# Folding the closing layernorm and residual into the last feed-forward group, with reordered table loads in the Q/K phase

A Trainium2 kernel in raw Bass, reviewed for correctness before it was run.

## The reference

~~~python
import numpy as np
import jax
import jax.numpy as jnp
def _softmax(x, axis=-1):
    return jax.nn.softmax(x, axis=axis)
def _gelu(x):
    return jax.nn.gelu(x, approximate=True)
def _silu(x):
    return jax.nn.silu(x)
def _sigmoid(x):
    return jax.nn.sigmoid(x)
def _layernorm(x, axis=-1, eps=1e-05):
    m = jnp.mean(x, axis=axis, keepdims=True)
    v = jnp.var(x, axis=axis, keepdims=True)
    return (x - m) / jnp.sqrt(v + eps)
def _scatter_add(tgt, idx, src, axis=0):
    return tgt.at[idx].add(src)
def _segment_sum(src, seg, n):
    return jax.ops.segment_sum(src, seg, n)
kernel_name = 'mk_sandwich_d1_jaxref_r4_0d2776'
def setup_inputs(seed: int=0):
    np.random.seed(seed)
    _w = jnp.asarray
    def _L0_attn_setup():
        import jax, jax.numpy as jnp
        import numpy as np
        EMBED = 1024
        HEADS = 16
        HEAD_DIM = EMBED // HEADS
        ROT = 64
        B, S = (1, 512)
        MASK_VAL = -1000000000.0
        def _rotate_every_two(x):
            r = jnp.stack((x[..., 1::2], x[..., ::2]), axis=-1)
            return r.reshape(x.shape)
        def _fixed_pos_embedding(seq_len, rot_dim):
            inv_freq = 1.0 / 10000.0 ** (jnp.arange(0, rot_dim, 2, dtype=jnp.float32) / rot_dim)
            t = jnp.arange(seq_len, dtype=jnp.float32)
            sinusoid = jnp.einsum('i,j->ij', t, inv_freq)
            return (jnp.sin(sinusoid), jnp.cos(sinusoid))
        def _apply_rotary(x, sin, cos):
            sin = jnp.repeat(sin[None, :, None, :], 2, axis=3)
            cos = jnp.repeat(cos[None, :, None, :], 2, axis=3)
            return x * cos + _rotate_every_two(x) * sin
        key = jax.random.key(seed)
        ks = jax.random.split(key, 5)
        sc = 0.02
        return {'hidden_states': jax.random.normal(ks[0], (B, S, EMBED), jnp.float32), 'Wq': jax.random.normal(ks[1], (EMBED, EMBED), jnp.float32) * sc, 'Wk': jax.random.normal(ks[2], (EMBED, EMBED), jnp.float32) * sc, 'Wv': jax.random.normal(ks[3], (EMBED, EMBED), jnp.float32) * sc, 'Wo': jax.random.normal(ks[4], (EMBED, EMBED), jnp.float32) * sc}
    _L0_attn_in = _L0_attn_setup()
    def _L0_ffn_setup():
        import jax, jax.numpy as jnp
        import numpy as np
        NF4 = jnp.array([-1.0, -0.6961928009986877, -0.5250730514526367, -0.39491748809814453, -0.28444138169288635, -0.18477343022823334, -0.09105003625154495, 0.0, 0.07958029955625534, 0.16093020141124725, 0.24611230194568634, 0.33791524171829224, 0.44070982933044434, 0.5626170039176941, 0.7229568362236023, 1.0], dtype=jnp.float32)
        BLOCK = 64
        def dequant_nf4(codes, scales):
            out_dim, in_dim = codes.shape
            vals = NF4[codes].reshape(out_dim, in_dim // BLOCK, BLOCK)
            return (vals * scales[:, :, None]).reshape(out_dim, in_dim)
        key = jax.random.key(seed)
        ks = jax.random.split(key, 7)
        H, I = (1024, 2752)
        B, S = (4, 512)
        return {'x': jax.random.normal(ks[0], (B, S, H), dtype=jnp.float32), 'gate_codes': jax.random.randint(ks[1], (I, H), 0, 16, dtype=jnp.int32), 'gate_scales': jax.random.uniform(ks[2], (I, H // BLOCK), dtype=jnp.float32) * 0.02, 'up_codes': jax.random.randint(ks[3], (I, H), 0, 16, dtype=jnp.int32), 'up_scales': jax.random.uniform(ks[4], (I, H // BLOCK), dtype=jnp.float32) * 0.02, 'down_codes': jax.random.randint(ks[5], (H, I), 0, 16, dtype=jnp.int32), 'down_scales': jax.random.uniform(ks[6], (H, I // BLOCK), dtype=jnp.float32) * 0.02}
    _L0_ffn_in = _L0_ffn_setup()
    _d = {'L0_attn_hidden_states': _L0_attn_in['hidden_states'], 'L0_attn_Wq': _L0_attn_in['Wq'], 'L0_attn_Wk': _L0_attn_in['Wk'], 'L0_attn_Wv': _L0_attn_in['Wv'], 'L0_attn_Wo': _L0_attn_in['Wo'], 'L0_ffn_gate_codes': _L0_ffn_in['gate_codes'], 'L0_ffn_gate_scales': _L0_ffn_in['gate_scales'], 'L0_ffn_up_codes': _L0_ffn_in['up_codes'], 'L0_ffn_up_scales': _L0_ffn_in['up_scales'], 'L0_ffn_down_codes': _L0_ffn_in['down_codes'], 'L0_ffn_down_scales': _L0_ffn_in['down_scales']}
    _x0 = _d['L0_attn_hidden_states']
    _d['L0_attn_hidden_states'] = jax.random.normal(jax.random.fold_in(jax.random.key(seed), 1), (1, 2048, 1024), dtype=_x0.dtype)
    del _x0
    return _d
def reference(L0_attn_hidden_states, L0_attn_Wq, L0_attn_Wk, L0_attn_Wv, L0_attn_Wo, L0_ffn_gate_codes, L0_ffn_gate_scales, L0_ffn_up_codes, L0_ffn_up_scales, L0_ffn_down_codes, L0_ffn_down_scales):
    def _L0_attn_ref(hidden_states, Wq, Wk, Wv, Wo):
        import jax, jax.numpy as jnp
        import numpy as np
        EMBED = 1024
        HEADS = 16
        HEAD_DIM = EMBED // HEADS
        ROT = 64
        B, S = (1, 512)
        MASK_VAL = -1000000000.0
        def _rotate_every_two(x):
            r = jnp.stack((x[..., 1::2], x[..., ::2]), axis=-1)
            return r.reshape(x.shape)
        def _fixed_pos_embedding(seq_len, rot_dim):
            inv_freq = 1.0 / 10000.0 ** (jnp.arange(0, rot_dim, 2, dtype=jnp.float32) / rot_dim)
            t = jnp.arange(seq_len, dtype=jnp.float32)
            sinusoid = jnp.einsum('i,j->ij', t, inv_freq)
            return (jnp.sin(sinusoid), jnp.cos(sinusoid))
        def _apply_rotary(x, sin, cos):
            sin = jnp.repeat(sin[None, :, None, :], 2, axis=3)
            cos = jnp.repeat(cos[None, :, None, :], 2, axis=3)
            return x * cos + _rotate_every_two(x) * sin
        b, s, e = hidden_states.shape
        q = (hidden_states @ Wq).reshape(b, s, HEADS, HEAD_DIM)
        k = (hidden_states @ Wk).reshape(b, s, HEADS, HEAD_DIM)
        v = (hidden_states @ Wv).reshape(b, s, HEADS, HEAD_DIM)
        sin, cos = _fixed_pos_embedding(s, ROT)
        q = jnp.concatenate([_apply_rotary(q[..., :ROT], sin, cos), q[..., ROT:]], axis=-1)
        k = jnp.concatenate([_apply_rotary(k[..., :ROT], sin, cos), k[..., ROT:]], axis=-1)
        q = q.transpose(0, 2, 1, 3)
        k = k.transpose(0, 2, 1, 3)
        v = v.transpose(0, 2, 1, 3)
        logits = jnp.einsum('bhqd,bhkd->bhqk', q, k)
        causal = jnp.tril(jnp.ones((s, s), dtype=bool))[None, None]
        logits = jnp.where(causal, logits, MASK_VAL)
        logits = logits / jnp.sqrt(jnp.float32(HEAD_DIM))
        attn = jax.nn.softmax(logits, axis=-1)
        out = jnp.einsum('bhqk,bhkd->bhqd', attn, v)
        out = out.transpose(0, 2, 1, 3).reshape(b, s, e)
        return out @ Wo
    def _L0_ffn_ref(x, gate_codes, gate_scales, up_codes, up_scales, down_codes, down_scales):
        import jax, jax.numpy as jnp
        import numpy as np
        NF4 = jnp.array([-1.0, -0.6961928009986877, -0.5250730514526367, -0.39491748809814453, -0.28444138169288635, -0.18477343022823334, -0.09105003625154495, 0.0, 0.07958029955625534, 0.16093020141124725, 0.24611230194568634, 0.33791524171829224, 0.44070982933044434, 0.5626170039176941, 0.7229568362236023, 1.0], dtype=jnp.float32)
        BLOCK = 64
        def dequant_nf4(codes, scales):
            out_dim, in_dim = codes.shape
            vals = NF4[codes].reshape(out_dim, in_dim // BLOCK, BLOCK)
            return (vals * scales[:, :, None]).reshape(out_dim, in_dim)
        Wg = dequant_nf4(gate_codes, gate_scales)
        Wu = dequant_nf4(up_codes, up_scales)
        Wd = dequant_nf4(down_codes, down_scales)
        gate = jnp.einsum('bsh,ih->bsi', x, Wg)
        up = jnp.einsum('bsh,ih->bsi', x, Wu)
        inter = jax.nn.silu(gate) * up
        return jnp.einsum('bsi,hi->bsh', inter, Wd)
    x = L0_attn_hidden_states
    x = x + _layernorm(_L0_attn_ref(_layernorm(x, axis=-1), L0_attn_Wq, L0_attn_Wk, L0_attn_Wv, L0_attn_Wo), axis=-1)
    x = x + _layernorm(_L0_ffn_ref(_layernorm(x, axis=-1), L0_ffn_gate_codes, L0_ffn_gate_scales, L0_ffn_up_codes, L0_ffn_up_scales, L0_ffn_down_codes, L0_ffn_down_scales), axis=-1)
    return x
_drawn_inputs = setup_inputs
def setup_inputs(seed=0):
    import zlib
    import numpy as np
    out = dict(_drawn_inputs(seed))
    spreads = {}
    factors = {}
    for name, (base, spread) in spreads.items():
        noise = np.random.default_rng([zlib.crc32(name.encode()), seed]).standard_normal(out[name].shape)
        drawn = base * np.exp(spread * noise) if base else spread * noise
        out[name] = jnp.asarray(drawn.astype(out[name].dtype))
    for name, factor in factors.items():
        out[name] = (out[name] * factor).astype(out[name].dtype)
    return out
~~~

## The kernel before

This version passed the check below.

Parts that the change does not touch are left out, as marked.

~~~python
from contextlib import ExitStack
import numpy as np
import concourse.bass as bass
from concourse import mybir
from concourse.alu_op_type import AluOpType as ALU
F32 = mybir.dt.float32
F16 = mybir.dt.float16
BF16 = mybir.dt.bfloat16
I32 = mybir.dt.int32
U32 = mybir.dt.uint32
ACT = mybir.ActivationFunctionType
AX_X = mybir.AxisListType.X
P = 128
S = 2048
E = 1024
HEADS = 16
D = E // HEADS
HALF = D // 2
I = 2752
BLOCK = 64
ST = S // P
KT = E // P
CH = 512
SC = S // CH
GW = 2 * P
NG = -(-I // GW)
IP = NG * GW
UNITS = KT * GW // CH
EPS = 1e-5
H_SCALE = 2.0 ** 10
W_SCALE = 2.0 ** 14
QKV_DOWN = 2.0 ** -20
P_SCALE = 2.0 ** 15
MASKED = -(2.0 ** 100)
# ... lines 35 to 38 left out
ZERO_CODE = 7
# ... lines 40 to 51 left out
BELOW = [nf4_line(0, 0), nf4_line(1, 2), nf4_line(3, 4), nf4_line(5, 6)]
ABOVE = [nf4_line(8, 9), nf4_line(10, 11), nf4_line(12, 13), nf4_line(14, 15)]
class Signal:
    def __init__(self, sem, credit=0):
        self.sem, self.credit = sem, credit
    def give(self, eng):
        eng.sem_inc(self.sem, self.credit)
    def done(self, eng, item):
        eng.wait_ge(self.sem, item + 1 + self.credit)
    def room(self, eng, item):
        eng.wait_ge(self.sem, item + 1)
class Loads:
    def __init__(self, sems, n=1):
        self.sems, self.n = sems, n
    def done(self, eng, slot, use):
        eng.wait_ge(self.sems[slot], (use + 1) * (16 * self.n))
class Step:
    def __init__(self, u, turn=None):
        self.u, self.turn = u, turn
    def has(self, k, n):
        return self.turn is not None or 0 <= self.u + k < n
    def item(self, k):
        return self.u + k if self.turn is None else self.turn * 2 + (self.u + k)
    def use(self, k):
        return (self.u + k) // 2 if self.turn is None else self.turn + (self.u + k) // 2
    def slot(self, k):
        return (self.u + k) % 2
def pipeline(eng, step, before, after, n):
    lo = after + after % 2
    hi = n - before - before % 2
# ... lines 82 to 100 left out
def build(nc, x, wq, wk, wv, wo, cos, sin, codes, scales, scales_flat, out):
    ctx = ExitStack()
    with ctx:
        def sb(name, shape, dt, c=ctx):
            return c.enter_context(nc.sbuf_tensor(name, shape, dt))
        def ps(name, shape, dt, c):
            return c.enter_context(nc.psum_tensor(name, shape, dt))
        def sem(name):
            return ctx.enter_context(nc.semaphore(name))
        def signal(name, credit=0):
            return Signal(sem(name), credit)
        def loads(name, slots=1, n=1):
            return Loads([sem(f"{name}{i}") for i in range(slots)], n)
        qk_dram = nc.dram_tensor("qk_pairs", (2, HEADS, 2, D, S), F16, kind="Internal").ap()
        x1_dram = nc.dram_tensor("x1_rows", (S, E), F32, kind="Internal").ap()
# ... lines 116 to 136 left out
        Q_, K_, O_, V_, G_, U_, D_ = range(7)
# ... lines 138 to 167 left out
        with nc.Block() as block:
            @block.sync
            def _(sp):
                wv_v = wv.rearrange("(k p) n -> p k n", p=P)
                for m in range(3):
                    sp.dma_start(flat[:, m, :], scales_flat[m]).then_inc(d_flat.sems[0], 16)
                for k in range(KT):
                    sp.dma_start(wv_f32[:, k, :], wv_v[:, k, :]).then_inc(d_wv.sems[k], 16)
            @block.gpsimd
            def _(pool):
# ... lines 178 to 218 left out
            def _(a):
                s_fac0.done(a, 0)
                for k in range(KT):
                    a.activation(wv_pair[:, 0, k, :], wv_f32[:, k, :], ACT.Copy,
                                 scale=col(wfac, V_)).then_inc(s_wvhi.sem, 1)
        c0.close()
        def layernorm_stats(v, chain, parts, st, variance):
            for n, part in enumerate(parts):
                chain.link(v.bn_stats(st[:, 6 * n:6 * n + 6], part))
            chain.stop()
            v.bn_aggr(st[:, 12:14], st[:, 0:12]).then_inc(variance.sem, 1)
        def inverse_root(pool, st, own, root, i):
            pool.tensor_tensor(st[:, 13:14], st[:, 13:14], eps[:, :], ALU.add).then_inc(own.sem, 1)
            own.done(pool, i)
            pool.tensor_tensor(st[:, 14:15], st[:, 13:14], minus_half[:, :], ALU.pow).then_inc(root.sem, 1)
# ... lines 234 to 258 left out
        with nc.Block() as block:
# ... lines 260 to 263 left out
            def _(sp):
                def step(i, it, u):
                    s_h.room(sp, i)
                    sp.dma_start(xt[:, u, :], x_tiles[bass.ds(i, 1)].rearrange("a p e -> p (a e)")
                                 ).then_inc(d_x.sems[u], 16)
                    s_wm.room(sp, i)
                    for m in range(3):
                        sp.dma_start(wst[:, u, m, :], w_parts[m][bass.ds(i, 1)].rearrange("a p e -> p (a e)")
                                     ).then_inc(d_ws.sems[u], 16)
                with sp.Fori(0, ST // 2) as it:
                    for u in range(2):
# ... lines 275 to 303 left out
            def _(a):
# ... lines 305 to 307 left out
                def v_hi(i, u):
                    s_V.done(a, i)
                    a.activation(v_rows[:, bass.ds(i, 1), :, 0:D].rearrange("p a h d -> p (a h) d"),
                                 vp[:, u, :, :].rearrange("p n (h d) -> p (n h) d", d=D), ACT.Copy,
                                 scale=QKV_DOWN).then_inc(s_vhi.sem, 1)
                hi(0, 0)
                with a.Fori(0, ST // 2 - 1) as it:
# ... lines 315 to 321 left out
            def _(v):
                for s in (s_h, s_wm, s_tlo, s_vlo):
                    s.give(v)
                def rows(i, it, u):
                    chain = Chain(v, s_c1, i * CHAIN1)
                    d_x.done(v, u, it)
# ... lines 328 to 381 left out
        cos_sb = sb("cos_sb", [P, S], F32, c2)
        sin_sb = sb("sin_sb", [P, S], F32, c2)
        wt = sb("wt", [P, 2, KT, P], F32, c2)
        wt_pair = sb("wt_pair", [P, 2, 2, KT, P], F16, c2)
        swap = sb("swap", [P, 2, CH], F32, c2)
        rot = sb("rot", [P, 2, 2, CH], F32, c2)
        r_pair = sb("r_pair", [P, 2, 2, S], F16, c2)
        pq = ps("pq", [P, SC, CH], F32, c2)
        d_tab = loads("d_tab", 1, 2)
        d_wt = loads("d_wt", 2)
        d_qk = loads("d_qk", 2, 8)
        s_wthi = signal("s_wthi")
        s_wtlo = signal("s_wtlo", 2)
        s_pq = signal("s_pq", 2 * SC)
        s_sw = signal("s_sw")
        s_t1 = signal("s_t1", SC)
        s_t2 = signal("s_t2", 2)
        s_r = signal("s_r")
        s_rhi = signal("s_rhi", 2)
        s_rlo = signal("s_rlo", 2)
        JT = 2 * KT
        with nc.Block() as block:
            @block.sync
            def _(sp):
                sp.dma_start(cos_sb[:, :], cos).then_inc(d_tab.sems[0], 16)
                sp.dma_start(sin_sb[:, :], sin).then_inc(d_tab.sems[0], 16)
                for u in range(2):
                    sp.sem_inc(d_qk.sems[u], 16 * 8)
                def load(t, u):
                    s_wtlo.room(sp, t * 2 + u)
                    w = (wq, wk)[u]
                    sp.dma_start(wt[:, u, :, :], w[bass.ds(t, 1)].rearrange("a p (k c) -> p (a k) c", c=P)
                                 ).then_inc(d_wt.sems[u], 16)
                def store(t, u):
                    s_rlo.done(sp, (t * 2 + u) * SC + SC - 1)
                    for part in range(2):
                        for odd in range(2):
                            for h in range(2):
                                r0 = (odd * 2 + h) * HALF
                                sp.dma_start(
                                    qk_dram[u, bass.ds(t * 2 + h, 1), part, odd * HALF:(odd + 1) * HALF, :]
                                    .rearrange("a r s -> (a r) s"),
                                    r_pair[r0:r0 + HALF, u, part, :]).then_inc(d_qk.sems[u], 16)
                load(0, 0)
                load(0, 1)
                with sp.Fori(0, KT - 1) as t:
                    for u in range(2):
                        load(t + 1, u)
                        store(t, u)
                for u in range(2):
                    store(KT - 1, u)
                for u in range(2):
                    d_qk.done(sp, u, KT)
            @block.tensor
            def _(pe):
                s_pq.give(pe)
                with pe.Fori(0, KT) as t:
                    for u in range(2):
                        j = t * 2 + u
                        s_wtlo.done(pe, j)
                        for c in range(SC):
                            s_t1.room(pe, j * SC + c)
                            for k in range(KT):
                                for a, b in ((0, 0), (0, 1), (1, 0)):
                                    mm = pe.matmul(pq[:, c, :], wt_pair[:, u, a, k, :],
                                                   hT[:, b, k, c * CH:(c + 1) * CH],
                                                   start=(k == 0 and a == b), stop=(k == KT - 1 and a == 1))
                            mm.then_inc(s_pq.sem, 1)
            @block.scalar
            def _(a):
                s_rhi.give(a)
                def weights(t, u):
                    d_wt.done(a, u, t)
                    s_pq.room(a, (t * 2 + u) * SC + SC - 1)
                    a.activation(wt_pair[:, u, 0, :, :], wt[:, u, :, :], ACT.Copy,
                                 scale=col(wfac, (Q_, K_)[u])).then_inc(s_wthi.sem, 1)
                def swaps(t, u, c):
                    n = (t * 2 + u) * SC + c
# ... lines 460 to 463 left out
                def hi(t, u, c):
# ... lines 465 to 467 left out
                    a.activation(r_pair[:, u, 0, c * CH:(c + 1) * CH], rot[:, c % 2, 0, :], ACT.Copy,
                                 scale=QKV_DOWN).then_inc(s_rhi.sem, 1)
                def tile(t, u, last):
                    for c in range(SC):
                        swaps(t, u, c)
# ... lines 473 to 482 left out
            def _(v):
# ... lines 484 to 486 left out
                def weights(t, u):
                    s_wthi.done(v, t * 2 + u)
                    v.scalar_tensor_tensor(out=wt_pair[:, u, 1, :, :], in0=wt[:, u, :, :],
                                           scalar=col(wfac, (Q_, K_)[u]), in1=wt_pair[:, u, 0, :, :],
                                           op0=ALU.mult, op1=ALU.subtract).then_inc(s_wtlo.sem, 1)
                def tile(t, u, last):
                    for c in range(SC):
                        n = (t * 2 + u) * SC + c
# ... lines 495 to 505 left out
                        v.tensor_tensor(rot[:, c % 2, 0, :], rot[:, c % 2, 0, :], rot[:, c % 2, 1, :],
                                        ALU.add).then_inc(s_r.sem, 1)
                        s_rhi.done(v, n)
                        v.scalar_tensor_tensor(out=r_pair[:, u, 1, tok], in0=rot[:, c % 2, 0, :],
# ... lines 510 to 522 left out
        NT, NCH = len(tiles), sum(chunks)
        S_RING, P_RING, T_RING, PT_RING = 5, 8, 2, 4
# ... lines 525 to 528 left out
        LAG_EXP, LAG_T, LAG_PV = 4, 6, 8
        def slots(eng, slot):
            def look(t, z, last):
                def at(lag):
                    g0 = z - lag
# ... lines 534 to 568 left out
        with nc.Block() as block:
# ... lines 570 to 633 left out
            def _(a):
# ... lines 635 to 645 left out
                def hi(t, g0, g):
# ... lines 647 to 649 left out
                    a.activation(pt_pair[:, g0 % PT_RING, 0, 0:w * P], tp3[:, g0 % T_RING, 0:w * P],
                                 ACT.Copy, scale=P_SCALE).then_inc(s_pthi.sem, 1)
                def p_v_lo(t, g0, g):
                    m, c = place[g0]
# ... lines 654 to 663 left out
            def _(v):
# ... lines 665 to 681 left out
                def lo(t, g0, g):
                    w = width(*place[g0])
                    s_pthi.done(v, g)
                    v.scalar_tensor_tensor(out=pt_pair[:, g0 % PT_RING, 1, 0:w * P],
                                           in0=tp3[:, g0 % T_RING, 0:w * P], scalar=P_SCALE,
                                           in1=pt_pair[:, g0 % PT_RING, 0, 0:w * P], op0=ALU.mult,
                                           op1=ALU.subtract).then_inc(s_ptlo.sem, 1)
                def output(t, g0, g):
                    m, c = place[g0]
                    u, qt = tiles[m]
                    if c == chunks[m] - 1:
                        s_olo.done(v, t * NT + m)
                        o_at = o_rows[:, qt, bass.ds((t * 2 + u) * D, D)]
                        v.tensor_tensor(o_at, op[:, 0:D], o_lo[:, m % 2, :], ALU.add).then_inc(s_o.sem, 1)
                def slot(at):
                    for lag, stage in ((0, maximum), (LAG_T, lo), (LAG_PV, output)):
# ... lines 698 to 738 left out
        CHAIN4 = 8
        def scaled_variance(v, st, n, variance):
            v.tensor_scalar(st[:, 13:14], st[:, 13:14], col(coef, n), col(coef, n), ALU.mult, ALU.mult
                            ).then_inc(variance.sem, 1)
        def norm_scale(v, chain, st, n):
            chain.link(v.tensor_scalar(st[:, 14:15], st[:, 14:15], col(coef, n), None, ALU.mult))
            chain.wait()
            return v.tensor_scalar(st[:, 15:16], st[:, 12:13], st[:, 14:15], -1.0, ALU.mult, ALU.mult)
        with nc.Block() as block:
            @block.sync
            def _(sp):
# ... lines 750 to 752 left out
                for k in range(KT):
                    s_wolo.room(sp, k)
                    sp.dma_start(xres[:, k % 2, :], wo_v[:, k, :]).then_inc(d_wo.sems[k % 2], 16)
                s_wolo.done(sp, KT - 1)
                def load(st):
# ... lines 758 to 760 left out
                    sp.dma_start(xres[:, u, :], x_tiles[bass.ds(i, 1)].rearrange("a p e -> p (a e)")
                                 ).then_inc(d_xr.sems[u], 16)
                def step(st):
                    if st.has(-1, ST):
                        i, u = st.item(-1), st.slot(-1)
                        s_x1.done(sp, i)
                        sp.dma_start(x1_dram[bass.ds(i * P, P), :], xres[:, u, :]).then_inc(d_x1.sems[u], 16)
                    if st.has(1, ST):
                        load(st)
# ... lines 770 to 781 left out
            def _(pe):
                for s in (s_t4, s_mm, s_t5):
                    s.give(pe)
                s_wolo.done(pe, KT - 1)
                def step(st):
                    if st.has(1, ST):
                        i = st.item(1)
# ... lines 789 to 813 left out
            def _(a):
                s_ap.give(a)
                for k in range(KT):
                    d_wo.done(a, k % 2, k // 2)
                    a.activation(wo_pair[:, 0, k, :], xres[:, k % 2, :], ACT.Copy,
                                 scale=col(wfac, O_)).then_inc(s_wohi.sem, 1)
                def step(st):
                    if st.has(-2, ST):
                        i = st.item(-2)
# ... lines 823 to 830 left out
                    if st.has(-1, ST):
# ... lines 832 to 834 left out
                        a.activation(at[:, u, :], ap4[:, u, :, :].rearrange("p n c -> p (n c)"), ACT.Identity,
                                     bias=st4[:, u, 15:16], scale=st4[:, u, 14:15]).then_inc(s_ap.sem, 1)
                pipeline(a, step, 2, 2, ST)
            @block.vector
            def _(v):
# ... lines 840 to 853 left out
                start = chain.at
                def step(st):
                    if st.has(-2, ST):
                        i = st.item(-2)
# ... lines 858 to 872 left out
                    if st.has(-1, ST):
# ... lines 874 to 880 left out
                        s_root4.done(v, i)
                        norm_scale(v, chain, s1, 1).then_inc(s_rs.sem, 1)
                        d_xr.done(v, u, st.use(-1))
                        s_ap.done(v, i)
                        v.tensor_tensor(xres[:, u, :], xres[:, u, :], at[:, u, :], ALU.add).then_inc(s_x1.sem, 1)
                        s_x1.done(v, i)
                        layernorm_stats(v, chain, (xres[:, u, 0:CH], xres[:, u, CH:E]), s2, s_var5)
# ... lines 888 to 904 left out
        line = sb("line", [P, 4, CH], F32, c5)
        below = sb("below", [P, 2, CH], F32, c5)
        above = sb("above", [P, CH], F32, c5)
        gp = ps("gp", [P, 2, 2, CH], F32, c5)
        yp = ps("yp", [P, 4, CH], F32, c5)
        offsets = sb("offsets", [P, 9], F32, c5)
        d_st = loads("d_st", 2, 3)
        s_off = signal("s_off")
        s_c7 = signal("s_c7", 2)
        s_L = signal("s_L", 1)
        s_use = signal("s_use", 6)
        s_nf = signal("s_nf")
        s_w = signal("s_w", 2)
        s_whi = signal("s_whi")
        s_wlo = signal("s_wlo")
        s_g = signal("s_g")
        s_u = signal("s_u", 1)
        s_sg = signal("s_sg")
        s_it = signal("s_it", 2)
        s_ihi = signal("s_ihi")
        s_ilo = signal("s_ilo", 2)
        s_y = signal("s_y", 16)
        s_add = signal("s_add", 4)
        s_z = signal("s_z")
        LEAD = 2 * UNITS
        PER = 3 * UNITS
        EVS = 2 * SC
        ADDS = 8 * SC
        LINE_ROOM = [-2, -2, -1, 0, 1, 1, 2, 3]
        def group_events(last):
            ev = []
            r = e = 0
            for c in range(SC):
                for _ in range(2):
                    ev += [("DQ", r), ("EV", e)]
                    r, e = r + 1, e + 1
                if c:
                    ev.append(("ADD", c - 1, r))
                    r += 1
            ev.append(("ADD", SC - 1, r))
            if last:
                ev = [("ADD", x[1], None) if x[0] == "ADD" and x[2] >= UNITS else x for x in ev
                      if not (x[0] == "DQ" and x[1] >= UNITS)]
            return ev
        def unit_place(r, par):
            m, q = divmod(r, UNITS)
# ... lines 951 to 954 left out
        def groups(eng, body):
            with eng.Fori(0, (NG - 1) // 2) as it:
                for par in range(2):
                    body(it * 2 + par, par, False)
            body(NG - 1, (NG - 1) % 2, True)
        assert NG % 2 == 1 and LEAD % 2 == 0 and PER % 2 == 0
        with nc.Block() as block:
            @block.sync
            def _(sp):
                def load(n, slot, m, g, q):
                    s_c7.room(sp, n)
                    s_w.room(sp, n)
                    cols = slice(q * CH, (q + 1) * CH)
                    sp.dma_start(cst[:, slot, :], codes[m][bass.ds(g, 1), :, cols].rearrange("a p c -> p (a c)")
                                 ).then_inc(d_st.sems[slot], 16)
                    for half in range(2):
                        sp.dma_start(sst[half * BLOCK:(half + 1) * BLOCK, slot, :],
                                     scales[m][bass.ds(g, 1), half, cols].to_broadcast([BLOCK, CH])
                                     ).then_inc(d_st.sems[slot], 16)
                for n in range(LEAD):
                    load(n, n % 2, n // UNITS, 0, n % UNITS)
                def body(g, par, last):
                    for r in range(UNITS if last else PER):
                        m, _, _, q = unit_place(r, par)
                        load(g * PER + (LEAD + r), r % 2, m, g if r < UNITS else g + 1, q)
                groups(sp, body)
            @block.gpsimd
            def _(pool):
                pool.memset(y_rows[:, :, :], 0.0).then_inc(s_z.sem, 1)
            @block.tensor
            def _(pe):
                s_u.give(pe)
                s_y.give(pe)
                def body(g, par, last):
                    def gate_up(c):
                        tok = slice(c * CH, (c + 1) * CH)
                        for t in range(2):
                            e = c * 2 + t
                            s_it.room(pe, g * EVS + e)
                            for m, s in ((0, s_g), (1, s_u)):
                                for k in range(KT):
                                    col0 = k * GW + t * P
                                    for a, b in ((0, 0), (0, 1), (1, 0)):
                                        mm = pe.matmul(gp[:, e % 2, m, :], wgu[:, par, m, a, col0:col0 + P],
                                                       xnT[:, b, k, tok], start=(k == 0 and a == b),
                                                       stop=(k == KT - 1 and a == 1))
                                mm.then_inc(s.sem, 1)
                    def down(c):
                        s_ilo.done(pe, g * EVS + (c * 2 + 1))
                        for j in range(SC):
                            for n in range(2):
                                d = c * 8 + j * 2 + n
                                s_add.room(pe, g * ADDS + d)
                                for t in range(2):
                                    for a, b in ((0, 0), (0, 1), (1, 0)):
# ... lines 1010 to 1023 left out
            def _(a):
# ... lines 1025 to 1028 left out
                def flush():
                    while pending:
                        pending.pop(0)()
                def dequantise(n, slot, use, m, hi_out, free):
                    d_st.done(a, slot, use)
                    s_L.done(a, n * 8 + (-1))
# ... lines 1035 to 1037 left out
                    for k, (slope, _) in enumerate(BELOW + ABOVE):
                        if k == 4:
                            flush()
                        a.wait_ge(s_use.sem, n * 6 + (6 + LINE_ROOM[k]))
                        a.activation(line[:, k % 4, :], code7[:, :], ACT.Identity, scale=slope,
                                     bias=offsets[:, k:k + 1]).then_inc(s_L.sem, 1)
                    def hi():
                        s_w.done(a, n)
# ... lines 1046 to 1052 left out
                def body(g, par, last):
                    for ev in group_events(last):
                        r = ev[2] if ev[0] == "ADD" else ev[1] if ev[0] == "DQ" else None
                        if r is not None:
                            m, hi_out, _, _ = unit_place(r, par)
                            free = ((lambda: s_y.done(a, g * ADDS + (-1))) if r < UNITS
                                    else (lambda: s_u.done(a, g * EVS + (-1))))
                            dequantise(g * PER + (LEAD + r), r % 2, g * (PER // 2) + ((LEAD + r) // 2), m,
                                       hi_out, free)
                        if ev[0] == "EV":
                            e = ev[1]
                            s_g.done(a, g * EVS + e)
                            s_ilo.room(a, g * EVS + e)
                            a.activation(sg[:, e % 2, :], gp[:, e % 2, 0, :], ACT.Silu, scale=col(coef, 2)
                                         ).then_inc(s_sg.sem, 1)
                            flush()
                            def hi(e=e):
                                s_it.done(a, g * EVS + e)
                                s_y.room(a, g * ADDS + (e // 2 * 8 + 7))
                                a.activation(inter[:, e // 2 % 2, 0, e % 2, :], sg[:, e % 2, :], ACT.Copy
                                             ).then_inc(s_ihi.sem, 1)
                            pending.append(hi)
                        if r is None and ev[0] == "ADD":
                            flush()
                    flush()
                flush()
                groups(a, body)
            @block.vector
            def _(v):
                for s in (s_use, s_w, s_it, s_ilo, s_add):
                    s.give(v)
                for k, (_, offset) in enumerate(BELOW + ABOVE):
                    v.memset(offsets[:, k:k + 1], offset)
                v.memset(offsets[:, 8:9], -float(ZERO_CODE)).then_inc(s_off.sem, 1)
                s_z.done(v, 0)
                pending = []
                def flush():
                    while pending:
                        pending.pop(0)()
                def dequantise(n, slot, m, lo_out, hi_out, beside=()):
                    beside = list(beside)
                    b = below[:, slot, :]
                    def first(out, k, op):
                        s_L.done(v, n * 8 + (k + 1))
                        v.scalar_tensor_tensor(out=out, in0=line[:, k % 4, :], scalar=0.0,
                                               in1=line[:, (k + 1) % 4, :], op0=op, op1=op).then_inc(s_use.sem, 1)
                    def more(out, k, op):
                        s_L.done(v, n * 8 + k)
                        v.wait_ge(s_use.sem, n * 6 + (6 + {2: 1, 3: 2, 6: 4, 7: 5}[k]))
                        v.tensor_tensor(out, out, line[:, k % 4, :], op).then_inc(s_use.sem, 1)
                    def total():
                        v.wait_ge(s_use.sem, n * 6 + 12)
                        v.tensor_tensor(b, b, above[:, :], ALU.add).then_inc(s_nf.sem, 1)
                    def scale():
                        s_nf.done(v, n)
                        v.tensor_tensor(b, b, sst[:, slot, :], ALU.mult).then_inc(s_w.sem, 1)
                    ops = [lambda: first(b, 0, ALU.min), lambda: more(b, 2, ALU.min), lambda: more(b, 3, ALU.min),
                           lambda: first(above[:, :], 4, ALU.max), lambda: more(above[:, :], 6, ALU.max),
# ... lines 1111 to 1127 left out
                def body(g, par, last):
                    def add(c, k):
                        d = c * 8 + k
                        j, n = divmod(k, 2)
                        y_at = y_rows[:, c * SC + j, n * CH:(n + 1) * CH]
                        s_y.done(v, g * ADDS + d)
                        s_add.room(v, g * ADDS + d)
                        v.tensor_tensor(y_at, yp[:, d % 4, :], y_at, ALU.add).then_inc(s_add.sem, 1)
                    for ev in group_events(last):
                        r = ev[2] if ev[0] == "ADD" else ev[1] if ev[0] == "DQ" else None
                        adds = [lambda k=k, c=ev[1]: add(c, k) for k in range(8)] if ev[0] == "ADD" else []
                        if r is not None:
                            m, hi_out, lo_out, _ = unit_place(r, par)
                            dequantise(g * PER + (LEAD + r), r % 2, m, lo_out, hi_out, adds)
                        elif adds:
                            flush()
                            for f in adds:
                                f()
                        if ev[0] == "EV":
                            e = ev[1]
                            s_sg.done(v, g * EVS + e)
                            s_u.done(v, g * EVS + e)
                            v.scalar_tensor_tensor(out=sg[:, e % 2, :], in0=gp[:, e % 2, 1, :],
                                                   scalar=col(coef, 3), in1=sg[:, e % 2, :], op0=ALU.mult,
                                                   op1=ALU.mult).then_inc(s_it.sem, 1)
                            flush()
                            def lo(e=e):
                                s_ihi.done(v, g * EVS + e)
                                v.tensor_tensor(inter[:, e // 2 % 2, 1, e % 2, :], sg[:, e % 2, :],
                                                inter[:, e // 2 % 2, 0, e % 2, :], ALU.subtract
                                                ).then_inc(s_ilo.sem, 1)
                            pending.append(lo)
                    flush()
                groups(v, body)
        c5.close()
        c6 = ctx.enter_context(ExitStack())
        x1t = sb("x1t", [P, 2, E], F32, c6)
        yn = sb("yn", [P, 2, E], F32, c6)
        st6 = sb("st6", [P, 2, 16], F32, c6)
        d_x1l = loads("d_x1l", 2)
        d_out = loads("d_out", 2)
        s_c6 = sem("s_c6")
        s_raw6 = signal("s_raw6")
        s_var6 = signal("s_var6")
        s_eps6 = signal("s_eps6")
        s_root6 = signal("s_root6")
        s_rs6 = signal("s_rs6")
        s_yn = signal("s_yn", 2)
        s_out = signal("s_out", 2)
        CHAIN6 = 4
        with nc.Block() as block:
            out_tiles = out.rearrange("(t p) e -> t p e", p=P)
            x1_tiles = x1_dram.rearrange("(t p) e -> t p e", p=P)
            @block.sync
            def _(sp):
                for u in range(2):
                    sp.sem_inc(d_out.sems[u], 16)
                def step(st):
                    if st.has(1, ST):
                        i, u = st.item(1), st.slot(1)
                        d_out.done(sp, u, st.use(1))
                        sp.dma_start(x1t[:, u, :], x1_tiles[bass.ds(i, 1)].rearrange("a p e -> p (a e)")
                                     ).then_inc(d_x1l.sems[u], 16)
                    if st.has(0, ST):
                        i, u = st.item(0), st.slot(0)
                        s_out.done(sp, i)
                        sp.dma_start(out_tiles[bass.ds(i, 1)].rearrange("a p e -> p (a e)"), x1t[:, u, :]
                                     ).then_inc(d_out.sems[u], 16)
                pipeline(sp, step, 2, 2, ST)
                for u in range(2):
                    d_out.done(sp, u, ST // 2)
            @block.gpsimd
            def _(pool):
                with pool.Fori(0, ST // 2) as it:
                    for u in range(2):
                        s_var6.done(pool, it * 2 + u)
                        inverse_root(pool, st6[:, u, :], s_eps6, s_root6, it * 2 + u)
            @block.scalar
            def _(a):
                s_yn.give(a)
                def step(st):
                    if st.has(0, ST):
                        i, u = st.item(0), st.slot(0)
                        s_rs6.done(a, i)
                        s_out.room(a, i)
                        a.activation(yn[:, u, :], y_rows[:, bass.ds(i, 1), :].rearrange("p a e -> p (a e)"),
                                     ACT.Identity, bias=st6[:, u, 15:16], scale=st6[:, u, 14:15]
                                     ).then_inc(s_yn.sem, 1)
                pipeline(a, step, 2, 2, ST)
            @block.vector
            def _(v):
                s_out.give(v)
                def step(st):
                    if st.has(1, ST):
                        i, u = st.item(1), st.slot(1)
                        chain = Chain(v, s_c6, i * CHAIN6)
                        s_yn.room(v, i)
                        y = y_rows[:, bass.ds(i, 1), :].rearrange("p a e -> p (a e)")
                        layernorm_stats(v, chain, (y[:, 0:CH], y[:, CH:E]), st6[:, u, :], s_raw6)
                        s_raw6.done(v, i)
                        scaled_variance(v, st6[:, u, :], 4, s_var6)
                        s_root6.done(v, i)
                        norm_scale(v, chain, st6[:, u, :], 4).then_inc(s_rs6.sem, 1)
                    if st.has(0, ST):
                        i, u = st.item(0), st.slot(0)
                        d_x1l.done(v, u, st.use(0))
                        s_yn.done(v, i)
                        v.tensor_tensor(x1t[:, u, :], x1t[:, u, :], yn[:, u, :], ALU.add
                                        ).then_inc(s_out.sem, 1)
                pipeline(v, step, 2, 2, ST)
        c6.close()
def kernel(**inputs):
    import concourse.bacc as bacc
    from concourse.bass_utils import run_bass_kernel_spmd
    x = np.ascontiguousarray(inputs["L0_attn_hidden_states"]).reshape(S, E)
    order = [h * D + 2 * i + odd for t in range(KT) for odd in range(2) for h in (2 * t, 2 * t + 1)
             for i in range(HALF)]
    def tiled(w):
        w = np.ascontiguousarray(w)[:, order].reshape(KT, P, KT, P)
        return np.ascontiguousarray(w.transpose(2, 1, 0, 3)).reshape(KT, P, E)
    inv_freq = (1.0 / np.float32(10000.0) ** (np.arange(0, D, 2, dtype=np.float32) / np.float32(D))
                ).astype(np.float32)
    angle = np.arange(S, dtype=np.float32)[:, None] * inv_freq[None, :]
    cos = np.ascontiguousarray(np.tile(np.cos(angle.astype(np.float64)).astype(np.float32).T, (4, 1)))
    sin = np.ascontiguousarray(np.tile(np.sin(angle.astype(np.float64)).astype(np.float32).T, (4, 1)))
    def padded(a, axis, n):
        widths = [(0, 0), (0, 0)]
        widths[axis] = (0, n - a.shape[axis])
        return np.pad(np.ascontiguousarray(a), widths)
    arrays = {"x": x, "wq": tiled(inputs["L0_attn_Wq"]), "wk": tiled(inputs["L0_attn_Wk"]),
              "wv": np.ascontiguousarray(inputs["L0_attn_Wv"]), "wo": np.ascontiguousarray(inputs["L0_attn_Wo"]),
              "cos": cos, "sin": sin}
    for name in ("gate", "up"):
        c = padded(inputs[f"L0_ffn_{name}_codes"], 0, IP).T.reshape(KT, P, NG, GW)
# ... lines 1262 to 1272 left out
    t = {k: nc.dram_tensor(f"in_{k}", a.shape, mybir.dt.from_np(a.dtype), kind="ExternalInput").ap()
         for k, a in arrays.items()}
    out = nc.dram_tensor("out_0", (S, E), F32, kind="ExternalOutput").ap()
# ... lines 1276 to 1282 left out
~~~

## The change

The final layernorm, residual add and store used to run in a block of their own after the feed-forward block. This version runs them inside that block: once the last group has summed a chunk of four row tiles, those rows are normalised and sent out while the tensor engine works on the next chunk. The row buffers `x1t` and `yn` are an F32 view of the half of `wgu` that the last group does not use. The rotary tables are loaded after the first weight tile, and the vector engine waits for the `y_rows` memset later, so that both phases start sooner.

~~~diff
--- before.py
+++ after.py
@@ -402,10 +402,8 @@
         JT = 2 * KT
         with nc.Block() as block:
             @block.sync
             def _(sp):
-                sp.dma_start(cos_sb[:, :], cos).then_inc(d_tab.sems[0], 16)
-                sp.dma_start(sin_sb[:, :], sin).then_inc(d_tab.sems[0], 16)
                 for u in range(2):
                     sp.sem_inc(d_qk.sems[u], 16 * 8)
                 def load(t, u):
                     s_wtlo.room(sp, t * 2 + u)
@@ -422,8 +420,10 @@
                                     qk_dram[u, bass.ds(t * 2 + h, 1), part, odd * HALF:(odd + 1) * HALF, :]
                                     .rearrange("a r s -> (a r) s"),
                                     r_pair[r0:r0 + HALF, u, part, :]).then_inc(d_qk.sems[u], 16)
                 load(0, 0)
+                sp.dma_start(cos_sb[:, :], cos).then_inc(d_tab.sems[0], 16)
+                sp.dma_start(sin_sb[:, :], sin).then_inc(d_tab.sems[0], 16)
                 load(0, 1)
                 with sp.Fori(0, KT - 1) as t:
                     for u in range(2):
                         load(t + 1, u)
@@ -925,8 +925,25 @@
         s_ilo = signal("s_ilo", 2)
         s_y = signal("s_y", 16)
         s_add = signal("s_add", 4)
         s_z = signal("s_z")
+        late = wgu[:, NG % 2, :, :, :].rearrange("p m a c -> p (m a c)").bitcast(F32).rearrange(
+            "p (b u e) -> p b u e", b=2, u=2)
+        x1t, yn = late[:, 0], late[:, 1]
+        st6 = sb("st6", [P, 2, 16], F32, c5)
+        d_x1l = loads("d_x1l", 2)
+        d_out = loads("d_out", 2)
+        s_c6 = sem("s_c6")
+        s_raw6 = signal("s_raw6")
+        s_var6 = signal("s_var6")
+        s_eps6 = signal("s_eps6")
+        s_root6 = signal("s_root6")
+        s_rs6 = signal("s_rs6")
+        s_yn = signal("s_yn", 2)
+        s_out = signal("s_out", 2)
+        CHAIN6 = 4
+        out_tiles = out.rearrange("(t p) e -> t p e", p=P)
+        x1_tiles = x1_dram.rearrange("(t p) e -> t p e", p=P)
         LEAD = 2 * UNITS
         PER = 3 * UNITS
         EVS = 2 * SC
         ADDS = 8 * SC
@@ -977,11 +994,32 @@
                     for r in range(UNITS if last else PER):
                         m, _, _, q = unit_place(r, par)
                         load(g * PER + (LEAD + r), r % 2, m, g if r < UNITS else g + 1, q)
                 groups(sp, body)
+                for u in range(2):
+                    sp.sem_inc(d_out.sems[u], 16)
+                s_u.done(sp, (NG - 1) * EVS - 1)
+                def rows(st):
+                    if st.has(1, ST):
+                        i, u = st.item(1), st.slot(1)
+                        d_out.done(sp, u, st.use(1))
+                        sp.dma_start(x1t[:, u, :], x1_tiles[bass.ds(i, 1)].rearrange("a p e -> p (a e)")
+                                     ).then_inc(d_x1l.sems[u], 16)
+                    if st.has(0, ST):
+                        i, u = st.item(0), st.slot(0)
+                        s_out.done(sp, i)
+                        sp.dma_start(out_tiles[bass.ds(i, 1)].rearrange("a p e -> p (a e)"), x1t[:, u, :]
+                                     ).then_inc(d_out.sems[u], 16)
+                pipeline(sp, rows, 2, 2, ST)
+                for u in range(2):
+                    d_out.done(sp, u, ST // 2)
             @block.gpsimd
             def _(pool):
                 pool.memset(y_rows[:, :, :], 0.0).then_inc(s_z.sem, 1)
+                with pool.Fori(0, ST // 2) as it:
+                    for u in range(2):
+                        s_var6.done(pool, it * 2 + u)
+                        inverse_root(pool, st6[:, u, :], s_eps6, s_root6, it * 2 + u)
             @block.tensor
             def _(pe):
                 s_u.give(pe)
                 s_y.give(pe)
@@ -1073,19 +1111,28 @@
                                              ).then_inc(s_ihi.sem, 1)
                             pending.append(hi)
                         if r is None and ev[0] == "ADD":
                             flush()
+                        if last and ev[0] == "ADD":
+                            for i in range(ev[1] * SC, (ev[1] + 1) * SC):
+                                norm_rows(i)
                     flush()
+                def norm_rows(i):
+                    u = i % 2
+                    s_rs6.done(a, i)
+                    s_out.room(a, i)
+                    a.activation(yn[:, u, :], y_rows[:, i, :], ACT.Identity, bias=st6[:, u, 15:16],
+                                 scale=st6[:, u, 14:15]).then_inc(s_yn.sem, 1)
+                s_yn.give(a)
                 flush()
                 groups(a, body)
             @block.vector
             def _(v):
-                for s in (s_use, s_w, s_it, s_ilo, s_add):
+                for s in (s_use, s_w, s_it, s_ilo, s_add, s_out):
                     s.give(v)
                 for k, (_, offset) in enumerate(BELOW + ABOVE):
                     v.memset(offsets[:, k:k + 1], offset)
                 v.memset(offsets[:, 8:9], -float(ZERO_CODE)).then_inc(s_off.sem, 1)
-                s_z.done(v, 0)
                 pending = []
                 def flush():
                     while pending:
                         pending.pop(0)()
@@ -1156,87 +1203,35 @@
                                 v.tensor_tensor(inter[:, e // 2 % 2, 1, e % 2, :], sg[:, e % 2, :],
                                                 inter[:, e // 2 % 2, 0, e % 2, :], ALU.subtract
                                                 ).then_inc(s_ilo.sem, 1)
                             pending.append(lo)
+                        if last and ev[0] == "ADD":
+                            for i in range(ev[1] * SC, (ev[1] + 1) * SC):
+                                statistics(i)
+                                if i:
+                                    output(i - 1)
+                    if last:
+                        output(ST - 1)
                     flush()
+                def statistics(i):
+                    u = i % 2
+                    chain = Chain(v, s_c6, i * CHAIN6)
+                    s_yn.room(v, i)
+                    if i % SC == 0:
+                        s_add.done(v, (NG - 1) * ADDS + (i // SC * 8 + 7))
+                    layernorm_stats(v, chain, (y_rows[:, i, 0:CH], y_rows[:, i, CH:E]), st6[:, u, :], s_raw6)
+                    s_raw6.done(v, i)
+                    scaled_variance(v, st6[:, u, :], 4, s_var6)
+                    s_root6.done(v, i)
+                    norm_scale(v, chain, st6[:, u, :], 4).then_inc(s_rs6.sem, 1)
+                s_z.done(v, 0)
+                def output(i):
+                    u = i % 2
+                    d_x1l.done(v, u, i // 2)
+                    s_yn.done(v, i)
+                    v.tensor_tensor(x1t[:, u, :], x1t[:, u, :], yn[:, u, :], ALU.add).then_inc(s_out.sem, 1)
                 groups(v, body)
         c5.close()
-        c6 = ctx.enter_context(ExitStack())
-        x1t = sb("x1t", [P, 2, E], F32, c6)
-        yn = sb("yn", [P, 2, E], F32, c6)
-        st6 = sb("st6", [P, 2, 16], F32, c6)
-        d_x1l = loads("d_x1l", 2)
-        d_out = loads("d_out", 2)
-        s_c6 = sem("s_c6")
-        s_raw6 = signal("s_raw6")
-        s_var6 = signal("s_var6")
-        s_eps6 = signal("s_eps6")
-        s_root6 = signal("s_root6")
-        s_rs6 = signal("s_rs6")
-        s_yn = signal("s_yn", 2)
-        s_out = signal("s_out", 2)
-        CHAIN6 = 4
-        with nc.Block() as block:
-            out_tiles = out.rearrange("(t p) e -> t p e", p=P)
-            x1_tiles = x1_dram.rearrange("(t p) e -> t p e", p=P)
-            @block.sync
-            def _(sp):
-                for u in range(2):
-                    sp.sem_inc(d_out.sems[u], 16)
-                def step(st):
-                    if st.has(1, ST):
-                        i, u = st.item(1), st.slot(1)
-                        d_out.done(sp, u, st.use(1))
-                        sp.dma_start(x1t[:, u, :], x1_tiles[bass.ds(i, 1)].rearrange("a p e -> p (a e)")
-                                     ).then_inc(d_x1l.sems[u], 16)
-                    if st.has(0, ST):
-                        i, u = st.item(0), st.slot(0)
-                        s_out.done(sp, i)
-                        sp.dma_start(out_tiles[bass.ds(i, 1)].rearrange("a p e -> p (a e)"), x1t[:, u, :]
-                                     ).then_inc(d_out.sems[u], 16)
-                pipeline(sp, step, 2, 2, ST)
-                for u in range(2):
-                    d_out.done(sp, u, ST // 2)
-            @block.gpsimd
-            def _(pool):
-                with pool.Fori(0, ST // 2) as it:
-                    for u in range(2):
-                        s_var6.done(pool, it * 2 + u)
-                        inverse_root(pool, st6[:, u, :], s_eps6, s_root6, it * 2 + u)
-            @block.scalar
-            def _(a):
-                s_yn.give(a)
-                def step(st):
-                    if st.has(0, ST):
-                        i, u = st.item(0), st.slot(0)
-                        s_rs6.done(a, i)
-                        s_out.room(a, i)
-                        a.activation(yn[:, u, :], y_rows[:, bass.ds(i, 1), :].rearrange("p a e -> p (a e)"),
-                                     ACT.Identity, bias=st6[:, u, 15:16], scale=st6[:, u, 14:15]
-                                     ).then_inc(s_yn.sem, 1)
-                pipeline(a, step, 2, 2, ST)
-            @block.vector
-            def _(v):
-                s_out.give(v)
-                def step(st):
-                    if st.has(1, ST):
-                        i, u = st.item(1), st.slot(1)
-                        chain = Chain(v, s_c6, i * CHAIN6)
-                        s_yn.room(v, i)
-                        y = y_rows[:, bass.ds(i, 1), :].rearrange("p a e -> p (a e)")
-                        layernorm_stats(v, chain, (y[:, 0:CH], y[:, CH:E]), st6[:, u, :], s_raw6)
-                        s_raw6.done(v, i)
-                        scaled_variance(v, st6[:, u, :], 4, s_var6)
-                        s_root6.done(v, i)
-                        norm_scale(v, chain, st6[:, u, :], 4).then_inc(s_rs6.sem, 1)
-                    if st.has(0, ST):
-                        i, u = st.item(0), st.slot(0)
-                        d_x1l.done(v, u, st.use(0))
-                        s_yn.done(v, i)
-                        v.tensor_tensor(x1t[:, u, :], x1t[:, u, :], yn[:, u, :], ALU.add
-                                        ).then_inc(s_out.sem, 1)
-                pipeline(v, step, 2, 2, ST)
-        c6.close()
 def kernel(**inputs):
     import concourse.bacc as bacc
     from concourse.bass_utils import run_bass_kernel_spmd
     x = np.ascontiguousarray(inputs["L0_attn_hidden_states"]).reshape(S, E)
~~~

## The check

The check is the build for the chip, then a run in the instruction-level simulator with its race detector on. The run must end, and the outputs must be finite and agree with the reference within bounds. The ways it can end:

A. it passes
B. a data race: two accesses to the same memory (SBUF, PSUM or DRAM) that nothing orders, a PSUM bank conflict among them
C. a semaphore race: a wait that different increments can meet, or an increment or clear that is not ordered with a wait and can change what the wait sees
D. deadlock or hang: instructions wait on each other for ever, whether the build finds the cycle, the simulator stops, or the run times out
E. NaN or inf turns up in an output or on the way
F. wrong values: finite, but they differ from the reference by more than the check allows
G. a read of memory that was never written or still holds another tile's data, or an access out of bounds
H. the build refuses the kernel: no space, an operand or instruction that the hardware rules do not allow, or a check of the builder such as low-precision accumulation
I. the chip stops the program with an error

## The review, before the run

**Reuse of `wgu` (highest risk).** `NG` is 11, so the last group is 10 with `par` 0, and `late` is `wgu[:, 1]`.
- Size: 2·2·2048 F16 is 4096 F32, which equals 2·2·1024. The merged dims are contiguous.
- Last writer: half 1 is filled during group 8 for group 9. Group 9 fills half 0. In group 10 `group_events(True)` keeps only DQ 0..3, the down weights.
- Last reader: the gate/up matmuls of group 9. `s_u.done(sp, (NG - 1) * EVS - 1)` waits for 79+1+1 = 81. That is the credit of 1 plus 80 events, so group 9's gate/up matmuls are finished. ACT already uses this same wait to refill `wgu`.
- ACT's writes of `yn` come after `s_rs6`. That follows group 10's adds, which follow PE work later than group 9. The earlier hi/lo writes are ordered through `s_whi`, `s_wlo` and PE.

**Deadlock in the last group.** The event order is DQ0 EV0 DQ1 EV1 DQ2 EV2 DQ3 EV3 ADD0 EV4 EV5 ADD1 EV6 EV7 ADD2 ADD3.
- At ADD0 ACT flushes hi(3) before `norm_rows(0)`. PE's down(0) therefore has all it needs, and it does not depend on EV4.
- Vector runs stat0, stat1, out0, stat2, out1, stat3, out2. stat2 needs `s_yn` ≥ 3, which is row 0.
- `norm_rows(2)` needs `s_out` ≥ 3, which is out0. `norm_rows(3)` needs out1. ACT thus leaves ADD0 without out3, which Vector runs after stat4 in ADD1.
- The later chunks repeat this pattern, and `output(ST - 1)` closes it.
- At ADD2 ACT's hi(7) precedes `norm_rows(8)`, so Vector's lo(7) and PE's down(3) can proceed.
- SP's last code load is n = 131. It needs only unit 129 consumed, which happens before ADD0, so the `x1t` loads are not stuck behind it.

**Row buffers and counts.**
- `x1t`: load i+2 waits on `d_out` for store i, which waits on `s_out`. The final wait is 9·16 = 144, the credit of 16 plus 8 stores per slot.
- `yn` is guarded by `s_out.room`. `st6` is guarded by `s_yn.room` against ACT and by `s_root6` against Pool.
- `d_x1l` has one load in flight per slot, so two loads cannot combine to meet one wait.
- `s_add.done(v, (NG - 1) * ADDS + (i // SC * 8 + 7))` covers all eight adds of the chunk. ADD c writes tiles 4c..4c+3, the same range that `statistics` reads.
- The chain calls per row and `CHAIN6` are unchanged.
- Pool serves 16 rows in order after its memset.

**Moved waits.**
- `s_z.done(v, 0)` still precedes `groups`, where `y_rows` is first read.
- `d_tab` still collects 32 before it is met. `load(0, 0)` now precedes the tables and needs the `s_wtlo` credit. A Vector wait on `d_tab` before that credit would deadlock. Those lines are not shown, but the visible engine bodies give their credits at the start.

**Other points.**
- `x1_dram` is written in an earlier block. The old version already read it without any new wait, so its stores must be waited for there.
- `norm_rows`, `statistics` and `output` are defined after `body` but before `groups` calls it.
- The semaphore count is unchanged. PSUM is unchanged. SBUF grows by 128 bytes per partition for `st6` during this phase.
- The arithmetic is the same as before.

**Least trusted place.** The `late` expression relies on `bitcast` from a 2-byte to a 4-byte dtype rescaling the last dim, which no shown line exercises. The tightness of SBUF in this phase is also not visible. The unshown Vector opening in the Q/K phase comes next.

Chances: A 0.82, B 0.04, C 0.02, D 0.04, E 0.005, F 0.02, G 0.015, H 0.035, I 0.005.

Forecast: A

## The result

The version passed the check.

## Which parts matter

Each of these was run through the same check:

- the change without its part at lines 981 to 981 (from `@block.gpsimd`) of the kernel before: deadlocked ("DeadlockException: Deadlock detected! / simulate(): machine quiescent with 42 timeline(s) still parked — deadlock: /   core 0 I-11706: parked on DeviceAcquire { device: Engine { engine: PE, component: WAIT_STAGE }, role: OTHER, parts: DeviceParts { mask: 65535, mode: 0 } }")
- the change without its part at lines 1087 to 1238 (from `s_z.done(v, 0)`) of the kernel before: was refused by the build ("ValueError: Tensor name 'st6' already used (TensorDebugInfo(tensor_name='st6', format='NHC', shape=VecI64([128, 2, 16]))) /   line 1325, in kernel: build(nc, t["x"], t["wq"], t["wk"], t["wv"], t["wo"], t["cos"], t["sin"], /   line 1214, in build: st6 = sb("st6", [P, 2, 16], F32, c6)")

## Why

The riskiest step lays `x1t` and `yn` over weight memory while the block still runs. `NG` is 11, so the last group is 10 and reads half 0. `wgu[:, NG % 2]` is half 1, last read by group 9's gate and up matmuls.

In that F16 half, `x1t` falls on the gate weights (`m` = 0) and `yn` on the up weights (`m` = 1). SP loads no row before `s_u.done(sp, (NG - 1) * EVS - 1)`, which waits for 81: the credit of 1 and 80 events. The up chain raises `s_u` after the gate chain of the same event, so both readers are finished.

ACT's first `yn` write follows `s_rs6`, hence the adds of chunk 0 in group 10. Taking half 0 instead would have put rows over weights that group 10 is still reading (not run).

The second place is the wait chain among ACT, Vector and SP. In the last group every `ADD` has `r` None, so Vector reaches `flush()` and the adds before `statistics`. ACT reaches `flush()` before `norm_rows`. At ADD0, ACT therefore issues hi(3) first, and Vector's lo(3) can follow.

Had `norm_rows` stood before that flush, ACT would wait at `s_rs6.done(a, i)` for row 0. Vector, still in the earlier flush, would wait at `s_ihi.done` for hi(3), which ACT would issue only later (not run).

The row counts also close. `statistics(2)` needs `s_yn` at 3, the credit of 2 plus row 0. `norm_rows(3)` needs `s_out` at 4, the credit plus outputs 0 and 1. Vector reaches output 1 right after `statistics(2)`.

The first run below shows that this chain needs SP's new part. Line 981 is where SP's code was inserted after `groups(sp, body)`. Without it nothing increments `d_x1l`. In ADD0, Vector passes `statistics(0)` and `statistics(1)`, then stops at `d_x1l.done(v, u, i // 2)` in `output(0)`. ACT passes rows 0 and 1 and stops at `s_rs6.done(a, i)` for row 2, which needs `statistics(2)`, and Vector issues that after `output(0)`. PE needs later Vector increments. The tool message names a parked PE instruction and 42 timelines, which fits. It does not tell which PE wait it was.

The third place is `y_rows`. `statistics` reads rows 4c to 4c+3 after `s_add.done(v, (NG - 1) * ADDS + (i // SC * 8 + 7))`, and the adds of chunk c write exactly those rows. The check on the first row of a chunk is enough for all four.

`s_z.done(v, 0)` moved down, but it still stands before `groups(v, body)`, where `add` reads `y_rows`. In the Q/K phase `d_tab` still collects both increments, and `load(0, 0)` needs only the credit of `s_wtlo`.

The second run leaves out the Vector changes from `s_z.done(v, 0)` on and the removal of the old block. It was refused because `st6` was declared twice. That is a name clash and says nothing about order or values.

The full version's pass shows that the build accepted the F16 to F32 view and the extra `st6`, and that no race was reported. No run isolates the `s_u` wait, the `s_z` move or the table loads. By the printed lines the `s_u` wait is not the sole guard of half 1: SP's last code load, n = 131, waits at `s_w.room(sp, n)` for unit 129, which Vector scales in DQ1 of group 10, after its EV0 has passed `s_u.done(v, g * EVS + e)` (not run without the `s_u` wait).

## On a chip

Nothing shown ran on a chip or gave a time, so neither the outputs there nor any gain in speed is established. The ScalarE skill page says the activation functions are piecewise fits and gives measured errors for `exp` and `sqrt`; nothing shown says whether the simulator reproduces the fit for `Silu`. The same page lists identity as filler in every table set, so on its account the interleaved `ACT.Identity` should not force table switches.

## The review in hindsight

The forecast was right. Two steps decided it. One traced the halves of `wgu` by group parity up to the 81 that `s_u` must reach. The other laid the last group's events out in order, so that each ACT wait could be set against the Vector instruction that meets it.

The second step also explains the deadlock when SP's part is missing, since `output(0)` sits directly in that chain.

The doubt over `bitcast` was fairly marked as unproven by any shown line, and the pass closes it. The statement that earlier hi and lo writes are ordered through `s_whi`, `s_wlo` and PE rests partly on lines left out. It agrees with the race-free run but was not shown by code.

## What to carry to other kernels

When a closing phase is folded into a running block, write out the last trip's event order for every engine and check that each new wait is met by something the other engine can reach without needing what comes after that wait. An inserted part on one queue can be what the others stand on: leaving out SP's loads and stores here stopped the whole kernel. A run that is refused for a duplicate name proves nothing about the ordering of the part it left out.
